# A change to a kernel

A Trainium2 kernel in raw Bass. Each change is traced through the code before it is run; then its result is given, and at the end why.

## The inputs

From the reference program:

~~~python
kernel_name = 'mk_adaln_d1_jaxref_r8_700f6c'
~~~

The reference program's inputs, by name, type and shape:

~~~text
L0_attn_hidden_states: float32 [4, 1024, 128]
L0_attn_Wqkv: float32 [384, 128]
L0_attn_bqkv: float32 [384]
L0_attn_Wd: float32 [128, 128]
L0_attn_bd: float32 [128]
L0_ffn_Wq: float32 [512, 128]
L0_ffn_keys: float32 [4, 128, 2, 64]
L0_ffn_down_embed: float32 [2048, 128]
L0_ffn_up_embed: float32 [2048, 128]
L0_ffn_Wg: float32 [512, 128]
L0_ffn_Wu: float32 [512, 128]
L0_ffn_Wd: float32 [128, 512]
L0_c: float32 [4, 128]
L0_wmod: float32 [128, 768]
~~~

## The kernel

This version passes the check below. Parts that the changes do not touch are left out, as marked.

~~~python
import concourse.bass as bass
from concourse import mybir
from contextlib import ExitStack
F32 = mybir.dt.float32
BF16 = mybir.dt.bfloat16
U32 = mybir.dt.uint32
ALU = mybir.AluOpType
ACT = mybir.ActivationFunctionType
AX = mybir.AxisListType
B, S, D = 4, 1024, 128
P = 128
NI = S // P
H, HD = 16, 8
G2 = H // 2
SCALE = HD ** -0.5
EPS = 1e-5
INTER, RH, NKEY, NEXP, TOPK = 512, 4, 128, 2048, 8
# ... lines 18 to 20 left out
KR = 48
NCH = NEXP // NKEY
PICKS = RH * TOPK
NT = PICKS
QT = 4
# ... lines 26 to 28 left out
C_ID, C_MASK, C_BONES = 0, P, 2 * P
C_COS = C_BONES + H
C_SIN = C_COS + S
C_DZ = C_SIN + S
C_IOTA = C_DZ + HD + 1
C_GRP = C_IOTA + NKEY
C_ALL = C_GRP + P // NT
def constants():
    import numpy as np
    c = np.zeros((P, C_ALL), np.float32)
    c[:, C_ID:C_ID + P] = np.eye(P)
    c[:, C_MASK:C_MASK + P] = np.triu(np.full((P, P), BIG), 1)
    row = np.arange(P)
    hh, d, g2 = row // 64, row // 8 % 8, row % 8
    c[row, C_BONES + 2 * g2 + hh] = 1.0
    t = np.arange(S, dtype=np.float32)
    cos, sin = np.cos(t), np.sin(t)
    c[:, C_COS:C_COS + S] = np.where(d[:, None] < 2, cos[None], 1.0)
    c[:, C_SIN:C_SIN + S] = np.where(d[:, None] == 0, -sin[None], np.where(d[:, None] == 1, sin[None], 0.0))
    c[:, C_DZ + HD] = 1.0
# ... lines 49 to 51 left out
def adaln_block(nc, x, wqkv, bqkv, wd, bd, wq, keys, down, up, wg, wu, wd2, cc, wmod, cst_in, out):
    ctx = ExitStack()
    with ctx:
        def sb(name, shape, dt=F32, at=ctx):
            return at.enter_context(nc.sbuf_tensor(name, shape, dt))
        def sem(name):
            return ctx.enter_context(nc.semaphore(name))
        def dram(name, shape, dt):
            return nc.dram_tensor(name, shape, dt, kind="Internal").ap()
        qs_d = dram("qs_d", [B, 2, KR, G2, S], BF16)
        ks_d = dram("ks_d", [B, 2, KR, G2, S], BF16)
        ed_d = dram("ed_d", [4, P, G2, 2, P], F32)
        dT_d = dram("dT_d", [P, NCH, D], F32)
        cst = sb("cst", [P, C_ALL])
        mod = sb("mod", [P, B, 6, D])
        wT = sb("wT", [P, 24, D])
# ... lines 68 to 82 stand in the diff
            "xa_ld", "xr_ld", "tab_ld",
            "ac_ready", "at_ps", "at_sb", "y_ps", "h2_ready", "var2", "sd2", "h2T_ps", "h2T_sb", "gu_ps", "sg", "act",
            "mlp_ps", "q_ps", "q_sb", "sim_ps", "sim_red", "sub_ready", "ex_ready",
            "hot_y", "r_ready", "w_ps", "g_ready", "su_ps", "su_sb", "acc_ps", "out_ready", "out_st",
            "dve", "passed_dve", "passed_pe", "passed_pool")
        s = {n: sem(n) for n in names}
        def link(eng, ins, own, count):
            count[0] += 1
            ins.then_inc(own, 1)
            eng.wait_ge(own, count[0])
        def run(parts):
            for _ in parts:
                pass
        def wait_alone(eng, what, value, passed):
            eng.wait_ge(s[what], value)
            eng.sem_inc(s[passed], 1)
        att = ExitStack()
        kall = sb("kall", [P, B, G2, S], BF16, at=att)
        ldg = sb("ldg", [P, B, NI, H], at=att)
        identb = sb("identb", [P, P], BF16, at=att)
        maskb = sb("maskb", [P, P], BF16, at=att)
        mx = sb("mx", [P, G2, P], BF16, at=att)
        qa = sb("qa", [P, 2, 2, G2, P], BF16, at=att)
        prep = ExitStack()
        xin = sb("xin", [P, B, NI, D], at=prep)
        stage = sb("stage", [P, 5, S], at=prep)
# ... lines 109 to 114 stand in the diff
        sc = sb("sc", [P, B], at=prep)
        scb = sb("scb", [P, B, P], at=prep)
        tmpm = sb("tmpm", [P, B, D], at=prep)
        st = sb("st", [P, NI, 6], at=prep)
        mv = sb("mv", [P, NI, 2], at=prep)
        sd = sb("sd", [P, NI], at=prep)
        rs = sb("rs", [P, NI], at=prep)
        hn = sb("hn", [P, NI, D], at=prep)
        wm = hn[:, 0:6, :].rearrange("p m d -> p (m d)")
        hT = sb("hT", [P, S], at=prep)
        t1, t2, qf, kf, prod = (stage[:, k, :] for k in range(5))
        over = ExitStack()
        dT = sb("dT", [P, NCH, D], at=over)
        over.close()
        qkp = sb("qkp", [P, 2, 3, S], BF16, at=prep)
        prep.close()
        qm = sb("qm", [P, 2, 2, G2, P], BF16, at=att)
        ed = sb("ed", [P, 4, G2, 2, P], at=att)
        et = sb("et", [P, 2, 8, P], at=att)
        mraw = sb("mraw", [P, 2, 2, G2, 2], at=att)
        mfin = sb("mfin", [P, G2, 2], at=att)
        esub = sb("esub", [P, 2, 2, H], at=att)
        es = sb("es", [P, 2, 2, H], at=att)
        rts = sb("rts", [P, 4, P], at=att)
        rsb = sb("rsb", [P, 2, 2, H, HD + 1], at=att)
        rdn = sb("rdn", [P, 2, 2 * H], at=att)
        rdb = sb("rdb", [P, NB], at=att)
        rn = sb("rn", [P, 2, 2, H, HD], at=att)
        rr = sb("rr", [P, 2, H, HD], at=att)
        xb = cst[:, C_COS:C_COS + 2 * NB * NB].rearrange("p (e j i) -> p e j i", e=2, j=NB)
        zb = sb("zb", [P, NB, NB], at=att)
        tb = sb("tb", [P, NB, NB], at=att)
        vt = sb("vt", [P, 2 * H, NB], at=att)
# ... lines 148 to 191 left out
        def block_of(s_):
            return s_ // 2
        def batch(s_, bb):
            return 2 * (s_ % 2) + bb
# ... lines 196 to 202 left out
        for s_ in range(STEPS):
# ... lines 204 to 238 left out
        for s_ in range(STEPS):
# ... lines 240 to 256 left out
        for s_ in range(STEPS):
# ... lines 258 to 292 left out
        at = 0
        for ss in range(STEPS - 1):
            at = max(at, next(g_ for g_ in range(LAST) if (ss, 1) in back_at[g_]) + 1)
            begin_at[at] = ss
            if block_of(ss + 1) <= 2:
                room = first[ss + 1] + len(chunks_of(ss + 1)) - at
                quota = -(-NOPS // room)
            else:
                quota = 3 if block_of(ss + 1) > 3 else 4
# ... lines 302 to 308 left out
            elif block_of(ss + 1) <= 2:
                latest = first[ss + 2] - 1
            else:
                latest = slot(ss + 2, 0, 2 * block_of(ss + 2))
            behind = 1 if block_of(ss + 1) > 2 else 0
            for k in range(7):
                groups_at[min(at + behind + k, latest)].append((ss, k))
        rT = pb[3][:, 0:512].rearrange("p (g n) -> p g n", g=4)
        solver = pb[3][:, 512:1024].rearrange("p (w b h d) -> p w b h d", w=2, b=2, h=H)
        px = solver[:, 0]
        pacc = solver[:, 1]
        def tile_of(c, e):
            at = c if e == 0 else (c + 2) % NC
            return slice(at * NB, (at + 1) * NB)
        def parity(view, e):
            return view.rearrange("p b (g e) d -> p b g e d", e=2)[:, :, :, e, :]
# ... lines 325 to 330 stand in the diff
        def spread_w(q):
            return pb[2][:, (q % 2) * 512:(q % 2) * 512 + 512].rearrange("p (j c g) -> p j c g", g=P // NT, c=NCH)
        def acc(i):
            return pb[3][:, (i % 2) * 512:(i % 2) * 512 + B * D].rearrange("p (b d) -> p b d", b=B)
# ... lines 335 to 350 stand in the diff
            ld(wnat[:, 16:20, :], wd2.rearrange("p (t d) -> p t d", d=P))
            kn = wnat[:, 20:24, :].rearrange("k (q m) (e n) -> k q m e n", q=2, e=2)
# ... lines 353 to 387 stand in the diff
            for s_ in range(STEPS):
                if s_ + 2 < STEPS:
                    sp.wait_ge(s["qm_ready"], 2 * s_ + 2)
                    load_qa(s_ + 2)
                for bb in range(2):
                    sp.wait_ge(s["ed_masked"], 2 * s_ + bb + 1)
                    sp.dma_start(ed_d[edn(s_, bb)], ed[:, edn(s_, bb), :, :, :]).then_inc(s[ed_st[bb]], 16)
                if s_ >= 2:
                    sp.wait_ge(s["z_ready"], s_ - 1)
                for bb in range(2):
                    sp.wait_ge(s[ed_st[bb]], 16 * (s_ + 1))
                    for c in range(NC):
                        sp.dma_start(xb[c * NB + bb * H:c * NB + (bb + 1) * H, s_ % 2, :, :],
                                     ed_d[edn(s_, bb), c * NB:(c + 1) * NB, :, :, c * NB:(c + 1) * NB].rearrange("j g e i -> (g e) j i")
                                     ).then_inc(s[x_ld[s_ % 2]], 16)
            sp.wait_ge(s["e_lg"], CHUNKS)
            for b in range(B):
                sp.dma_start(xs[:, b, 0:1, :], x[b, 0:P].rearrange("(i p) d -> p i d", p=P)).then_inc(s["xa_ld"], 16)
            sp.wait_ge(s["dT_st"], 16)
            sp.dma_start(down_s[:, :, :], dT_d).then_inc(s["tab_ld"], 16)
            sp.dma_start(up_s[:, :, :], up.rearrange("(c p) d -> p c d", p=P)).then_inc(s["tab_ld"], 16)
            for b in range(B):
                sp.dma_start(xs[:, b, 1:NI, :], x[b, P:S].rearrange("(i p) d -> p i d", p=P)).then_inc(s["xr_ld"], 16)
            for i in range(NI):
                sp.wait_ge(s["out_ready"], i + 1)
                sp.dma_start(out[:, i * P:(i + 1) * P, :].rearrange("b p d -> p b d"), xs[:, :, i, :]).then_inc(s["out_st"], 16)
            sp.wait_ge(s["out_st"], 16 * NI)
# ... lines 415 to 428 stand in the diff
                link(g, ins, s["pool_link"], n)
            def clear_inverse(ss):
                if ss:
                    g.wait_ge(s["z_ready"], ss)
                lk(nc.gpsimd.memset(zb[:, :, :], 0.0))
                nc.gpsimd.memset(zb[:, :, :].rearrange("p k i -> p (k i)")[:, 0:NB * NB:NB + 1], 1.0).then_inc(s["zb_ready"], 1)
            def mask(s_, bb):
                wait_alone(g, "exp_done", chunk(s_, bb, 1) + 1, "passed_pool")
                block_ed = ed[:, edn(s_, bb), :, :, :]
                nc.gpsimd.affine_select(out=block_ed, in_=block_ed, compare_op=ALU.is_ge, fill=zero, base=0,
                                        pattern=[[0, G2], [0, 2], [1, P]], channel_multiplier=-1).then_inc(s["ed_masked"], 1)
            def scaled(ss):
# ... lines 441 to 443 left out
                nc.gpsimd.tensor_tensor(xb[:, par, :, :], xb[:, par, :, :], rdb[:, :].unsqueeze(1).broadcast_to([P, NB, NB]), ALU.mult).then_inc(s["xb_ready"], 1)
            def right_side(ss):
                i, pr, par = block_of(ss), ss % 2, ss % 2
                to = rn[:, par, :, :, :]
                g.wait_ge(s["es_ready"], ss + 1)
                if ss >= 2:
                    g.wait_ge(s["px_done"], 4 * (ss - 1))
                lk(nc.gpsimd.tensor_tensor(to, a_all[:, 2 * pr:2 * pr + 2, i, :, 0:HD], es[:, par, :, :].unsqueeze(3).broadcast_to([P, 2, H, HD]), ALU.mult))
                g.wait_ge(s["r_evac"], 2 * ss + 2)
                lk(nc.gpsimd.tensor_tensor(to, to, rsb[:, par, :, :, 0:HD], ALU.add))
                g.wait_ge(s["rd_ready"], ss + 1)
                nc.gpsimd.tensor_tensor(to, to, rdn[:, par, :].rearrange("p (b h) -> p b h", b=2).unsqueeze(3).broadcast_to([P, 2, H, HD]), ALU.mult).then_inc(s["rn_ready"], 1)
            for s_ in range(STEPS):
                mask(s_, 0)
                mask(s_, 1)
                clear_inverse(s_)
                scaled(s_)
# ... lines 461 to 496 stand in the diff
                src = turn_bank("e", k)[:, :].rearrange("p (e k i) -> p e k i", e=2, k=4)
                if n < 2:
                    if n == 0 and s_ >= 2:
                        a.wait_ge(s["acc_done"], 3 * (s_ - 1))
                    dst = ed[:, edn(s_, bb), 4 * n:4 * n + 4, :, :].rearrange("p k e i -> p e k i")
                else:
                    m = off(s_, bb, n)
                    if m >= 2:
                        a.wait_ge(s[used_by[m - 2][0]], used_by[m - 2][1])
                    dst = et[:, m % 2, :, :].rearrange("p (e k) i -> p e k i", e=2)
                nc.scalar.activation(dst, src, ACT.Exp, scale=SCALE).then_inc(s["exp_done"], 1)
            def diagonal_weights(s_):
                a.wait_ge(s["mx_ready"], 2 * s_ + 2)
                if s_ >= 2:
                    a.wait_ge(s["rn_ready"], s_ - 1)
                nc.scalar.activation(es[:, s_ % 2, :, :], esub[:, s_ % 2, :, :], ACT.Exp, scale=SCALE).then_inc(s["es_ready"], 1)
            def sums_out(g_):
                for s_, bb in r_at[g_]:
# ... lines 515 to 517 left out
                    nc.scalar.activation(rts[:, :, :].rearrange("p g n -> p (g n)"), pb[3][:, 0:512], ACT.Copy).then_inc(s["rT_sb"], 1)
            def sums_back(g_):
                for s_, bb in back_at[g_]:
# ... lines 521 to 523 left out
                    nc.scalar.activation(rsb[:, s_ % 2, bb, :, :].rearrange("p h d -> p (h d)"), turn_bank("r", 2 * s_ + bb)[:, 0:H * (HD + 1)], ACT.Copy).then_inc(s["r_evac"], 1)
            def solved(ss, c):
                i, pr = block_of(ss), ss % 2
                rows = slice(c * NB, (c + 1) * NB)
                a.wait_ge(s["px_done"], 4 * ss + c + 1)
                for e in range(2):
                    done = nc.scalar.activation(parity(a_all[rows, 2 * pr:2 * pr + 2, i, :, 0:HD], e), parity(px[tile_of(c, e), :, :, :], e), ACT.Copy)
# ... lines 531 to 535 left out
            def turn_attention(i):
                nc.scalar.activation(ac.rearrange("p b (h d) -> p b h d", d=HD), a_all[:, :, i, :, 0:HD], ACT.Copy).then_inc(s["ac_ready"], 1)
                a.wait_ge(s["at_ps"], i + 1)
                nc.scalar.activation(aT.rearrange("p b n -> p (b n)"), pb[0][:, 0:512], ACT.Copy).then_inc(s["at_sb"], 1)
            def turn_normed(i):
# ... lines 541 to 543 left out
                nc.scalar.activation(h2T[:, :, :].rearrange("p b n -> p (b n)"), pb[0][:, 0:512], ACT.Copy).then_inc(s["h2T_sb"], 1)
# ... lines 545 to 550 left out
            def queries(i):
                for c in range(4):
                    a.wait_ge(s["q_ps"], 4 * i + c + 1)
                    nc.scalar.activation(qT[:, c, :, :].rearrange("p b n -> p (b n)"), pb[0][:, (c % 2) * 512:(c % 2) * 512 + 512], ACT.Copy).then_inc(s["q_sb"], 1)
# ... lines 555 to 557 left out
            def expert_gates(i):
                if i:
                    a.wait_ge(s["acc_ps"], i)
                for c in range(NCH):
                    a.wait_ge(s["su_ps"], NCH * i + c + 1)
# ... lines 563 to 586 left out
            for i in range(NI):
                if i + 1 < NI:
                    turn_normed(i + 1)
                    gates(i + 1)
                    queries(i + 1)
                    expert_gates(i + 1)
                    selection(i + 1)
                if i + 2 < NI:
                    turn_attention(i + 2)
# ... lines 596 to 649 stand in the diff
                if k:
                    if jobs[k - 1][0] == "unit":
                        pe.wait_ge(s["max_red"], units_of[k])
                    else:
                        pe.wait_ge(s["qm_ready"], turns_of[k])
                if kind == "turn":
                    pe.wait_ge(s["mx_ready"], turns_of[k] + 1)
                    for g2 in range(G2):
                        last = mm(pb[0][:, g2 * P:(g2 + 1) * P], mx[:, g2, :], identb[:, :], start=True, stop=True)
                    last.then_inc(s["mT_done"], 1)
                    return
# ... lines 661 to 667 stand in the diff
                last_block = c0 + w == (i + 1) * P
                for m in range(count):
                    for hh in range(2):
                        place = pb[0][:, hh * 512 + m * w:hh * 512 + (m + 1) * w]
                        last = mm(place, qa[64 * hh:64 * hh + KR, par, bb, g0 + m, :], kall[64 * hh:64 * hh + KR, batch(s_, bb), g0 + m, c0:c0 + w],
                                  start=True, stop=not last_block, skip_group_check=True)
                if last_block:
                    for m in range(count):
                        for hh in range(2):
                            last = mm(pb[0][:, hh * 512 + (m + 1) * w - P:hh * 512 + (m + 1) * w], identb[:, :], maskb[:, :], start=False, stop=True, skip_group_check=True)
                last.then_inc(s["max_lg"], 1)
            def scores(which):
                s_, bb, n = chunk_list[which]
                i, par = block_of(s_), s_ % 2
                if n == 0 or n == 2:
                    pe.wait_ge(s["qm_ready"], 2 * s_ + bb + 1)
                bank_free(pe, "e", which)
                to = turn_bank("e", which)
                for k, g2, hh, j in blocks(i, n):
                    last = mm(to[:, k * P:(k + 1) * P], kall[64 * hh:64 * hh + KR + 2, batch(s_, bb), g2, j * P:(j + 1) * P],
                              qm[64 * hh:64 * hh + KR + 2, par, bb, g2, :], start=True, stop=True)
                last.then_inc(s["e_lg"], 1)
            def sums_back(g_):
                for s_, bb in back_at[g_]:
                    pe.wait_ge(s["rT_sb"], 2 * s_ + bb + 1)
                    bank_free(pe, "r", 2 * s_ + bb)
                    to = turn_bank("r", 2 * s_ + bb)[:, 0:H * (HD + 1)].rearrange("p (g q d) -> p g q d", g=4, q=4)
                    for g4 in range(4):
                        last = mm(to[:, g4], rts[:, g4, :], pick, start=True, stop=True)
                    last.then_inc(s["rn_ps"], 1)
            started = set()
            def weighted_sums(g_):
                for s_, bb, n, ends in sums_at[g_]:
                    i = block_of(s_)
# ... lines 702 to 751 left out
            def attention_out(i):
                pe.wait_ge(s["ac_ready"], i + 1)
                if i:
                    pe.wait_ge(s["su_sb"], NCH * i)
# ... lines 756 to 770 left out
            def gates(i, cs=range(4)):
                pe.wait_ge(s["h2T_sb"], i + 1)
                for c in cs:
# ... lines 774 to 776 left out
                    mm(pair(c)[:, 512:1024], wT[:, 12 + c, :], hx, start=True, stop=True).then_inc(s["gu_ps"], 1)
            def queries(i):
                pe.wait_ge(s["act"], 4 * i + 4)
                for c in range(4):
                    if c >= 2:
                        pe.wait_ge(s["q_sb"], 4 * i + c - 1)
                    mm(pb[0][:, (c % 2) * 512:(c % 2) * 512 + 512], wT[:, 4 + c, :], hx, start=True, stop=True).then_inc(s["q_ps"], 1)
# ... lines 784 to 801 left out
            def expert_gates(i):
                pe.wait_ge(s["sim_red"], 4 * i + 4)
                for c in range(NCH):
                    if c >= 2:
                        pe.wait_ge(s["su_sb"], NCH * i + c - 1)
                    mm(pb[0][:, (c % 2) * 512:(c % 2) * 512 + 512], down_s[:, c, :], hx, start=True, stop=True).then_inc(s["su_ps"], 1)
# ... lines 808 to 875 left out
            for i in range(NI):
                more = i + 1 < NI
                run(spread(i, 0))
                if more:
                    turn_normed(i + 1)
                between(spread(i, 1), expert_sum(i, 0))
                if more:
                    gates(i + 1)
                between(spread(i, 2), expert_sum(i, 1))
                if more:
# ... lines 886 to 890 left out
                if more:
# ... lines 892 to 894 left out
                if more:
                    expert_gates(i + 1)
                if i + 2 < NI:
                    attention_out(i + 2)
        @block.vector
        def _(v):
            V = nc.vector
            n = [0]
            def lk(ins):
                link(v, ins, s["dve"], n)
# ... lines 905 to 914 stand in the diff
                bsrc = wrow[0:1, qk * D:(qk + 1) * D].rearrange("p (g e d) -> p e d g", g=G2, e=2)
                for w in range(2):
                    dst = wp[:, 2 * qk + w, :].rearrange("p (e d g) -> p e d g", e=2, g=G2)
                    bdst = brow[0:1, 2 * qk + w, :].rearrange("p (e d g) -> p e d g", e=2, g=G2)
# ... lines 919 to 940 stand in the diff
                lk(V.tensor_scalar(mod[:, :, m, :], mod[:, :, m, :], 0.0, 2.0, ALU.is_ge, ALU.mult))
                lk(V.tensor_scalar(mod[:, :, m, :], mod[:, :, m, :], -1.0, None, ALU.add))
# ... lines 943 to 999 stand in the diff
                if kind == "turn":
                    run(meanwhile)
                    v.wait_ge(s["mT_done"], turns_of[k] + 1)
                    V.tensor_tensor(qm[:, par, bb, :, :].rearrange("p g n -> p (g n)"), qa[:, par, bb, :, :].rearrange("p g n -> p (g n)"), pb[0][:, :],
                                    ALU.add).then_inc(s["qm_ready"], 1)
                    return
                g0, count, c0, w = max_units(s_)[u]
                for _ in range(3):
                    next(meanwhile, None)
                v.wait_ge(s["max_lg"], units_of[k] + 1)
                V.reduce_max(mraw[:, bb, :, g0:g0 + count, c0 // 512], pb[0][:, :].rearrange("p (e n) -> p e n", e=2)[:, :, 0:count * w].rearrange("p e (m n) -> p e m n", n=w),
                             AX.X).then_inc(s["max_red"], 1)
                if u < len(max_units(s_)) - 1:
                    return
                v.wait_ge(s["max_red"], units_of[k] + 1)
# ... lines 1015 to 1020 left out
                if 2 * s_ + bb:
                    v.wait_ge(s["mT_done"], 2 * s_ + bb)
                lk(V.tensor_scalar(mrow[:, :, :, KR], mf, -1.0, None, ALU.mult))
                lk(V.scalar_tensor_tensor(mrow[:, :, :, KR + 1], mf, -1.0, mrow[:, :, :, KR], ALU.mult, ALU.subtract))
                eb = esub[:, par, bb, :].rearrange("p (g e) -> p g e", e=2)
                lb = ldg[:, batch(s_, bb), i, :].rearrange("p (g e) -> p g e", e=2)
                if s_ >= 2:
                    v.wait_ge(s["es_ready"], s_ - 1)
                lk(V.tensor_tensor(eb, lb, mrow[:, :, :, KR], ALU.add))
                V.tensor_tensor(eb, eb, mrow[:, :, :, KR + 1], ALU.add).then_inc(s["mx_ready"], 1)
            def begin_inverse(ss):
# ... lines 1032 to 1038 left out
                v.sem_inc(s["rd_ready"], 1)
                lk(V.transpose(rdb[:, :], rdn[:, par, :]))
                v.wait_ge(s["dve"], n[0])
                v.sem_inc(s["rdb_ready"], 1)
            def inverse(ss):
# ... lines 1044 to 1046 left out
                for j in range(NB - 1):
                    w, u = NB - 1 - j, j + 1
                    v.wait_ge(s["dve"], n[0])
                    V.tensor_tensor(tb[:, 0:u, 0:w], xb[:, par, j:j + 1, u:].broadcast_to([P, u, w]),
                                    zb[:, 0:u, j:j + 1].broadcast_to([P, u, w]), ALU.mult).then_inc(s["dve"], 1)
# ... lines 1052 to 1054 left out
                    V.tensor_tensor(zb[:, 0:u, u:], zb[:, 0:u, u:], tb[:, 0:u, 0:w], ALU.add).then_inc(s["dve"], 1)
# ... lines 1056 to 1062 left out
            def next_rows(ss, c):
# ... lines 1064 to 1069 left out
                V.tensor_tensor(rr[rows, :, :, :], rr[rows, :, :, :], rn[rows, par, :, :, :], ALU.add).then_inc(s["rr_ready"], 1)
            def attention_out(i):
# ... lines 1072 to 1076 left out
                for t in range(B):
                    V.bn_stats(st2[:, t, :], xs[:, t, i, :]).then_inc(s["dve"], 1)
                n[0] += B
                v.wait_ge(s["dve"], n[0])
                for t in range(B):
                    V.bn_aggr(mv2[:, t, :], st2[:, t, :]).then_inc(s["dve"], 1)
                n[0] += B
                v.wait_ge(s["dve"], n[0])
                V.tensor_scalar(rs2[:, :], mv2[:, :, 1], EPS, None, ALU.add).then_inc(s["var2"], 1)
            def normed(i):
                v.wait_ge(s["sd2"], i + 1)
                lk(V.reciprocal(rs2[:, :], sd2[:, :]))
                for t in range(B):
                    V.tensor_scalar(h2[:, t, :], xs[:, t, i, :], mv2[:, t, 0:1], rs2[:, t:t + 1], ALU.subtract, ALU.mult).then_inc(s["dve"], 1)
# ... lines 1091 to 1093 left out
                V.tensor_tensor(h2[:, :, :], h2[:, :, :], mod[:, :, 3, :], ALU.add).then_inc(s["h2_ready"], 1)
            def gates(i):
                for c in range(4):
                    v.wait_ge(s["sg"], 4 * i + c + 1)
                    V.tensor_tensor(hid[:, c, :, :].rearrange("p b n -> p (b n)"), sg[:, c % 2, :], pair(c)[:, 512:1024], ALU.mult).then_inc(s["act"], 1)
# ... lines 1099 to 1115 left out
            def selection(i):
# ... lines 1117 to 1129 left out
                V.tensor_tensor(wsub[:, :, :], scs[:, :, :], scs[:, :, 0:1].broadcast_to([P, TH, TOPK]), ALU.subtract).then_inc(s["sub_ready"], 1)
# ... lines 1131 to 1163 left out
            def one_hots(i, t):
# ... lines 1165 to 1175 left out
                V.tensor_tensor(hoty[:, m % 2, :, :].rearrange("p j (k e) -> p j k e", e=4), iy4[:, mine, :].unsqueeze(2).broadcast_to(keys),
                                iotab[:, :].rearrange("p (k e) -> p k e", e=4).unsqueeze(1).broadcast_to(keys), ALU.is_equal).then_inc(s["hot_y"], 1)
                yield
                for part in range(3):
                    V.tensor_tensor(r4[:, part, m % 2, :, :, :], hotx[:, :, :, :], w4[:, part, mine, :].unsqueeze(2).broadcast_to(shape), ALU.mult).then_inc(s["r_ready"], 1)
                    yield
            def weigh(i, t):
                if t == 0:
                    v.wait_ge(s["su_sb"], NCH * (i + 1))
                for k in range(QT):
                    q = QT * (B * i + t) + k
                    part = su[:, :, t, :].rearrange("p c (g j) -> p c g j", j=NT)[:, :, :, k * (NT // QT):(k + 1) * (NT // QT)]
                    v.wait_ge(s["w_ps"], q + 1)
                    V.tensor_tensor(part, part, spread_w(q).rearrange("p j c g -> p c g j"), ALU.mult).then_inc(s["g_ready"], 1)
# ... lines 1190 to 1195 left out
            def finish(i):
                v.wait_ge(s["acc_ps"], i + 1)
                lk(V.tensor_tensor(tf, acc(i), mod[:, :, 5, :], ALU.mult))
                V.tensor_tensor(xs[:, :, i, :], xs[:, :, i, :], tf, ALU.add).then_inc(s["out_ready"], 1)
# ... lines 1200 to 1248 left out
            for i in range(NI):
                more = i + 1 < NI
# ... lines 1251 to 1282 left out
~~~

## The check

Each version is built for the chip and then run in the instruction-level simulator with its race detector on. The run must end, and the outputs must be finite and agree with the reference within bounds. A version can fail by a data race, a semaphore race, a deadlock, NaN or inf, wrong values, a read of memory that it has not written, or a refusal by the build. The simulator fills memory that was never written with NaN and refuses most reads of bytes that still belong to an earlier tile.

## Change 1, to the kernel above

~~~diff
--- before.py
+++ after.py
@@ -68,15 +68,16 @@
         bdrow = sb("bdrow", [1, 2, D])
         bdp = sb("bdp", [1, 3, D], BF16)
         onesb = sb("onesb", [1, P], BF16)
+        onesk = sb("onesk", [2, S], BF16)
         ones1 = sb("ones1", [1, P])
         a_all = sb("a_all", [P, B, NI, H, HD + 1])
         ident = cst[:, C_ID:C_ID + P]
         pb = [ctx.enter_context(nc.psum_tensor(f"pb{i}", [P, 1024], F32)) for i in range(4)]
         names = (
-            "w_in", "c_ready", "wt_ps", "wt_sb", "silu_c", "scb", "mod_ps", "mod_sb", "setup_dve", "pool_c", "bias_ps",
-            "h_ready", "hT_ps", "hT_sb", "var_ready", "sd_ready", "proj", "rope", "parts", "parts_st", "prod_ready",
+            "w_first", "w_in", "c_ready", "wt_ps", "wt_sb", "silu_c", "scb", "mod_ps", "mod_sb", "setup_dve", "bias_ps", "bcol_sb",
+            "h_ready", "hT_ps", "hT_sb", "var_ready", "sd_ready", "proj", "rope", "parts", "q_st0", "q_st1", "k_st0", "k_st1", "prod_ready",
             "ld_ps", "ld_sb", "v_ps", "v_sb", "dT_st",
-            "ka_ld", "kb_ld", "q_ld0", "q_ld1", "max_lg", "max_red", "mx_ready", "mT_done", "qm_ready", "es_ready",
+            "k1_ld", "ka_ld0", "ka_ld1", "kb_ld", "q_ld0", "q_ld1", "max_lg", "max_red", "mx_ready", "mT_done", "qm_ready", "es_ready",
             "e_lg", "exp_done", "av_done", "ed_masked", "ed_st0", "ed_st1", "x_ld0", "x_ld1",
             "r_done", "rT_sb", "rn_ps", "r_evac",
             "rd_ready", "rdb_ready", "xb_ready", "zb_ready", "pool_link", "rn_ready", "z_ready", "px_done", "acur", "acc_done", "rr_ready",
@@ -109,6 +110,7 @@
         wnat = stage[:, :, :].rearrange("p f (t d) -> p (f t) d", d=D)
         wrow = sb("wrow", [1, 3 * D], at=prep)
         brow = sb("brow", [1, 4, P], at=prep)
+        wvp = sb("wvp", [1, 3, 4, D], BF16, at=prep)
         wp = sb("wp", [P, 4, P], at=prep)
         bcol = sb("bcol", [P, 4], at=prep)
         cT = sb("cT", [P, B], at=prep)
@@ -325,6 +327,8 @@
         pick = ident.rearrange("p (q n) -> p q n", q=4)[:, :, 0:HD + 1]
         q_ld = ("q_ld0", "q_ld1")
         x_ld = ("x_ld0", "x_ld1")
+        parts_st = (("q_st0", "q_st1"), ("k_st0", "k_st1"))
+        ka_ld = ("ka_ld0", "ka_ld1")
         ed_st = ("ed_st0", "ed_st1")
         def edn(s_, bb):
             return 2 * (s_ % 2) + bb
@@ -335,16 +339,21 @@
         def pair(c):
             return pb[1 - c % 2]
         block = ctx.enter_context(nc.Block())
-        NSETUP_IN = [0]
+        setup_in = {"w_first": 0, "w_in": 0}
         @block.sync
         def _(sp):
-            w = s["w_in"]
-            def ld(dst, src):
-                sp.dma_start(dst, src).then_inc(w, 16)
-                NSETUP_IN[0] += 1
-            ld(cst[:, :], cst_in)
-            ld(wnat[:, 0:3, :], wqkv.rearrange("(t p) d -> p t d", p=P))
-            ld(wnat[:, 3, :], wd)
+            def ld(dst, src, group="w_in"):
+                sp.dma_start(dst, src).then_inc(s[group], 16)
+                setup_in[group] += 1
+            with nc.allow_non_contiguous_dma(reason="512 elements"):
+                ld(cT[:, :], cc.rearrange("b k -> k b"), "w_first")
+            ld(cst[:, 0:C_COS], cst_in[:, 0:C_COS], "w_first")
+            ld(wnat[:, 0:3, :], wqkv.rearrange("(t p) d -> p t d", p=P), "w_first")
+            ld(wnat[:, 3, :], wd, "w_first")
+            ld(wm, wmod, "w_first")
+            ld(wrow[:, :], bqkv.rearrange("(a n) -> a n", a=1), "w_first")
+            ld(bdrow[:, 0, :], bd.rearrange("(a n) -> a n", a=1), "w_first")
+            ld(xin[:, 0, :, :], x[0].rearrange("(i p) d -> p i d", p=P), "w_first")
             ld(wnat[:, 4:8, :], wq.rearrange("(t p) d -> p t d", p=P))
             ld(wnat[:, 8:12, :], wg.rearrange("(t p) d -> p t d", p=P))
             ld(wnat[:, 12:16, :], wu.rearrange("(t p) d -> p t d", p=P))
@@ -353,35 +362,39 @@
             for h in range(RH):
                 ld(kn[:, :, h // 2, h % 2, :], keys[h])
             ld(wnat[:, 24:24 + NCH, :], down.rearrange("(c p) d -> p c d", p=P))
-            ld(wrow[:, :], bqkv.rearrange("(a n) -> a n", a=1))
-            ld(bdrow[:, 0, :], bd.rearrange("(a n) -> a n", a=1))
-            with nc.allow_non_contiguous_dma(reason="512 elements"):
-                ld(cT[:, :], cc.rearrange("b k -> k b"))
-            ld(wm, wmod)
-            for b in range(B):
+            ld(cst[:, C_COS:C_ALL], cst_in[:, C_COS:C_ALL])
+            for b in range(1, B):
                 ld(xin[:, b, :, :], x[b].rearrange("(i p) d -> p i d", p=P))
+            sp.wait_ge(s["c_ready"], 2)
+            for hh in range(2):
+                sp.dma_start(kall[64 * hh + KR:64 * hh + KR + 2, :, :, :].rearrange("p b g n -> p (b g) n"),
+                             onesk[:, :].unsqueeze(1).broadcast_to([2, B * G2, S])).then_inc(s["k1_ld"], 16)
             sp.wait_ge(s["wt_sb"], (24 + NCH) // 4)
             sp.dma_start(dT_d, dT[:, :, :]).then_inc(s["dT_st"], 16)
-            sp.sem_inc(s["parts_st"], 16)
-            with sp.Fori(0, B) as b:
+            def load_qa(s_):
+                i = block_of(s_)
+                for bb in range(2):
+                    for hh in range(2):
+                        sp.dma_start(qa[64 * hh:64 * hh + KR, s_ % 2, bb, :, :], qs_d[batch(s_, bb), hh, :, :, i * P:(i + 1) * P]).then_inc(s[q_ld[s_ % 2]], 16)
+            def load_pair(pr):
+                sp.wait_ge(s[parts_st[0][pr]], 16 * 24)
+                load_qa(pr)
+                sp.wait_ge(s[parts_st[1][pr]], 16 * 24)
+                for bb in range(2):
+                    b = batch(pr, bb)
+                    for hh in range(2):
+                        sp.dma_start(kall[64 * hh:64 * hh + KR, b, :, 0:P], ks_d[b, hh, :, :, 0:P]).then_inc(s[ka_ld[pr]], 16)
+            for b in range(B):
                 for qk, dst, order in ((0, qs_d, (0, 0, 1, 1, 0, 2)), (1, ks_d, (0, 1, 0, 1, 2, 0))):
                     sp.wait_ge(s["parts"], 2 * b + qk + 1)
                     for hh in range(2):
                         for r, part in enumerate(order):
                             sp.dma_start(dst[b, hh, r * HD:(r + 1) * HD, :, :].rearrange("d g s -> (d g) s"),
-                                         qkp[64 * hh:64 * hh + 64, qk, part, :]).then_inc(s["parts_st"], 16)
-            sp.wait_ge(s["parts_st"], 16 * 24 * B + 16)
-            sp.wait_ge(s["pool_c"], 1)
-            def load_qa(s_):
-                i = block_of(s_)
-                for bb in range(2):
-                    for hh in range(2):
-                        sp.dma_start(qa[64 * hh:64 * hh + KR, s_ % 2, bb, :, :], qs_d[batch(s_, bb), hh, :, :, i * P:(i + 1) * P]).then_inc(s[q_ld[s_ % 2]], 16)
-            load_qa(0)
-            for b in range(B):
-                for hh in range(2):
-                    sp.dma_start(kall[64 * hh:64 * hh + KR, b, :, 0:P], ks_d[b, hh, :, :, 0:P]).then_inc(s["ka_ld"], 16)
-            load_qa(1)
+                                         qkp[64 * hh:64 * hh + 64, qk, part, :]).then_inc(s[parts_st[qk][b // 2]], 16)
+                    if (b, qk) == (2, 0):
+                        sp.wait_ge(s["c_ready"], 5)
+                        load_pair(0)
+            load_pair(1)
             for b in range(B):
                 for hh in range(2):
                     sp.dma_start(kall[64 * hh:64 * hh + KR, b, :, P:S], ks_d[b, hh, :, :, P:S]).then_inc(s["kb_ld"], 16)
@@ -415,14 +428,10 @@
         @block.gpsimd
         def _(g):
             nc.gpsimd.memset(ones1[:, :], 1.0).then_inc(s["c_ready"], 1)
+            nc.gpsimd.memset(onesk[:, :], 1.0).then_inc(s["c_ready"], 1)
             nc.gpsimd.memset(a_all[:, :, :, :, :], 1.0).then_inc(s["c_ready"], 1)
             nc.gpsimd.memset(mx[:, :, :], 0.0).then_inc(s["c_ready"], 1)
             nc.gpsimd.memset(qa[:, :, :, :, :], 0.0).then_inc(s["c_ready"], 1)
-            for hh in range(2):
-                g.wait_ge(s["c_ready"], 4 + hh)
-                nc.gpsimd.memset(kall[64 * hh + 32:64 * hh + 64, :, :, :], 1.0).then_inc(s["c_ready"], 1)
-            g.wait_ge(s["c_ready"], 6)
-            g.sem_inc(s["pool_c"], 1)
             zero = g.to_reg(0.0)
             n = [0]
             def lk(ins):
@@ -461,36 +470,41 @@
                 right_side(s_)
         @block.scalar
         def _(a):
-            a.wait_ge(s["w_in"], 16 * NSETUP_IN[0])
+            a.wait_ge(s["w_first"], 16 * setup_in["w_first"])
             nc.scalar.activation(sc[:, :], cT[:, :], ACT.Silu).then_inc(s["silu_c"], 1)
-            for n in range((24 + NCH) // 4):
+            def weights_turned(n):
                 a.wait_ge(s["wt_ps"], n + 1)
                 to = wT[:, 4 * n:4 * n + 4, :] if n < 6 else dT[:, 4 * n - 24:4 * n - 20, :]
                 nc.scalar.activation(to, pb[n % 4][:, 0:512].rearrange("p (t d) -> p t d", d=D), ACT.Copy).then_inc(s["wt_sb"], 1)
-            for b in range(B):
-                a.wait_ge(s["mod_ps"], b + 1)
-                nc.scalar.activation(mod[:, b, :, :].rearrange("p m d -> p (m d)"), pb[b][:, 0:768], ACT.Copy).then_inc(s["mod_sb"], 1)
             def deviations(b):
                 a.wait_ge(s["var_ready"], b + 1)
                 nc.scalar.activation(sd[:, :], rs[:, :], ACT.Sqrt).then_inc(s["sd_ready"], 1)
             def turned(b):
                 a.wait_ge(s["hT_ps"], b + 1)
                 nc.scalar.activation(hT[:, :], pb[0][:, :], ACT.Copy).then_inc(s["hT_sb"], 1)
-            def values(b, more):
-                if more:
+            def values(b):
+                a.wait_ge(s["v_ps"], b + 1)
+                nc.scalar.activation(a_all[:, b, :, :, 0:HD].rearrange("p i h d -> p (i h) d"), pb[3][:, :].rearrange("p (m d) -> p m d", d=HD), ACT.Copy).then_inc(s["v_sb"], 1)
+            def diagonal_logits(b):
+                a.wait_ge(s["ld_ps"], b + 1)
+                nc.scalar.activation(ldg[:, b, :, :].rearrange("p i h -> p (i h)"), pb[0][:, 0:NI * H], ACT.Copy).then_inc(s["ld_sb"], 1)
+            weights_turned(0)
+            for b in range(B):
+                a.wait_ge(s["mod_ps"], b + 1)
+                nc.scalar.activation(mod[:, b, :, :].rearrange("p m d -> p (m d)"), pb[b][:, 0:768], ACT.Copy).then_inc(s["mod_sb"], 1)
+            deviations(0)
+            a.wait_ge(s["w_in"], 16 * setup_in["w_in"])
+            for n in range(1, (24 + NCH) // 4):
+                weights_turned(n)
+            a.wait_ge(s["c_ready"], 5)
+            turned(0)
+            for b in range(B):
+                if b + 1 < B:
                     deviations(b + 1)
-                a.wait_ge(s["v_ps"], b + 1)
-                nc.scalar.activation(a_all[:, b, :, :, 0:HD].rearrange("p i h d -> p (i h) d"), pb[0][:, :].rearrange("p (m d) -> p m d", d=HD), ACT.Copy).then_inc(s["v_sb"], 1)
-                if more:
+                values(b)
+                if b + 1 < B:
                     turned(b + 1)
-                a.wait_ge(s["ld_ps"], b + 1)
-                nc.scalar.activation(ldg[:, b, :, :].rearrange("p i h -> p (i h)"), pb[3][:, 0:NI * H], ACT.Copy).then_inc(s["ld_sb"], 1)
-            a.wait_ge(s["c_ready"], 4)
-            deviations(0)
-            turned(0)
-            with a.Fori(0, B - 1) as b:
-                values(b, True)
-            values(B - 1, False)
+                diagonal_logits(b)
             def exponents(k):
                 s_, bb, n = chunk_list[k]
                 a.wait_ge(s["e_lg"], k + 1)
@@ -596,54 +610,73 @@
         @block.tensor
         def _(pe):
             mm = nc.tensor.matmul
-            pe.wait_ge(s["w_in"], 16 * NSETUP_IN[0])
-            for n in range((24 + NCH) // 4):
-                if n >= 4:
-                    pe.wait_ge(s["wt_sb"], n - 3)
+            pe.wait_ge(s["w_first"], 16 * setup_in["w_first"])
+            def turn_weights(n):
                 for t in range(4):
                     last = mm(pb[n % 4][:, t * P:(t + 1) * P], wnat[:, 4 * n + t, :], ident, start=True, stop=True)
                 last.then_inc(s["wt_ps"], 1)
+            turn_weights(0)
             pe.wait_ge(s["scb"], 1)
-            pe.wait_ge(s["wt_sb"], (24 + NCH) // 4)
+            pe.wait_ge(s["wt_sb"], 1)
             for b in range(B):
                 mm(pb[b][:, 0:512], scb[:, b, :], wm[:, 0:512], start=True, stop=True)
                 mm(pb[b][:, 512:768], scb[:, b, :], wm[:, 512:768], start=True, stop=True).then_inc(s["mod_ps"], 1)
-            pe.wait_ge(s["c_ready"], 4)
+            pe.wait_ge(s["w_in"], 16 * setup_in["w_in"])
+            for n in range(1, (24 + NCH) // 4):
+                if n < 4:
+                    pe.wait_ge(s["mod_sb"], n + 1)
+                else:
+                    pe.wait_ge(s["wt_sb"], n - 3)
+                turn_weights(n)
+            pe.wait_ge(s["c_ready"], 5)
             pe.wait_ge(s["setup_dve"], 1)
-            pe.wait_ge(s["mod_sb"], B)
+            pe.wait_ge(s["wt_sb"], (24 + NCH) // 4)
             for n in range(4):
                 last = mm(pb[3][:, n:n + 1], brow[0:1, n, :], ones1[0:1, 0:1], start=True, stop=True)
             last.then_inc(s["bias_ps"], 1)
             def turn(b):
                 pe.wait_ge(s["h_ready"], b + 1)
+                if b >= 2:
+                    pe.wait_ge(s["ld_sb"], b - 1)
                 for t in range(NI):
                     last = mm(pb[0][:, t * P:(t + 1) * P], hn[:, t, :], ident, start=True, stop=True)
                 last.then_inc(s["hT_ps"], 1)
-            def project(b, more):
-                pe.wait_ge(s["hT_sb"], b + 1)
+            def project(b, qk):
+                if qk == 0:
+                    pe.wait_ge(s["hT_sb"], b + 1)
+                if b or qk:
+                    pe.wait_ge(s["rope"], 2 * (2 * b + qk))
+                for w in range(2):
+                    for half in range(2):
+                        last = mm(pb[1 + w][:, half * 512:(half + 1) * 512], wp[:, 2 * qk + w, :], hT[:, half * 512:(half + 1) * 512], start=True, stop=True)
+                last.then_inc(s["proj"], 1)
+            def values(b):
+                if b:
+                    pe.wait_ge(s["v_sb"], b)
+                else:
+                    pe.wait_ge(s["bcol_sb"], 1)
+                for half in range(2):
+                    for part in range(3):
+                        mm(pb[3][:, half * 512:(half + 1) * 512], onesb[0:1, :], wvp[0:1, part, :, :].rearrange("a t d -> a (t d)"), start=part == 0, stop=False, skip_group_check=True)
                 for t in range(NI):
-                    mm(pb[0][:, t * P:(t + 1) * P], hT[:, t * P:(t + 1) * P], wT[:, 2, :], start=True, stop=False)
-                    last = mm(pb[0][:, t * P:(t + 1) * P], ones1[0:1, :], wrow[0:1, 2 * D:3 * D], start=False, stop=True)
+                    last = mm(pb[3][:, t * P:(t + 1) * P], hT[:, t * P:(t + 1) * P], wT[:, 2, :], start=False, stop=True, skip_group_check=True)
                 last.then_inc(s["v_ps"], 1)
-                for qk in range(2):
-                    if qk:
-                        pe.wait_ge(s["rope"], 2 * b + 1)
-                    for w in range(2):
-                        for half in range(2):
-                            last = mm(pb[1 + w][:, half * 512:(half + 1) * 512], wp[:, 2 * qk + w, :], hT[:, half * 512:(half + 1) * 512], start=True, stop=True)
-                    last.then_inc(s["proj"], 1)
-                pe.wait_ge(s["v_sb"], b + 1)
-                if more:
-                    turn(b + 1)
+            def diagonal_logits(b):
                 pe.wait_ge(s["prod_ready"], b + 1)
                 for t in range(NI):
-                    last = mm(pb[3][:, t * H:(t + 1) * H], prod[:, t * P:(t + 1) * P], cst[:, C_BONES:C_BONES + H], start=True, stop=True)
+                    last = mm(pb[0][:, t * H:(t + 1) * H], prod[:, t * P:(t + 1) * P], cst[:, C_BONES:C_BONES + H], start=True, stop=True)
                 last.then_inc(s["ld_ps"], 1)
-                pe.wait_ge(s["ld_sb"], b + 1)
             turn(0)
-            with pe.Fori(0, B - 1) as b:
-                project(b, True)
-            project(B - 1, False)
+            project(0, 0)
+            for b in range(B):
+                values(b)
+                project(b, 1)
+                if b + 1 < B:
+                    turn(b + 1)
+                    project(b + 1, 0)
+                diagonal_logits(b)
+            pe.wait_ge(s["ld_sb"], B)
+            pe.wait_ge(s["rope"], 4 * B)
             def max_job(k):
                 kind, s_, bb, u = jobs[k]
                 i, par = block_of(s_), s_ % 2
@@ -661,7 +694,9 @@
                 if u == 0 and bb == 0:
                     pe.wait_ge(s[q_ld[par]], 64 * (s_ // 2 + 1))
                     if s_ == 0:
-                        pe.wait_ge(s["ka_ld"], 16 * 2 * B)
+                        pe.wait_ge(s["k1_ld"], 32)
+                    if s_ < 2:
+                        pe.wait_ge(s[ka_ld[s_]], 16 * 4)
                     if s_ == 2:
                         pe.wait_ge(s["kb_ld"], 16 * 2 * B)
                 g0, count, c0, w = max_units(s_)[u]
@@ -905,10 +940,34 @@
             def restart():
                 v.sem_clear(s["dve"])
                 n[0] = 0
-            v.wait_ge(s["w_in"], 16 * NSETUP_IN[0])
-            v.wait_ge(s["c_ready"], 4)
-            V.tensor_copy(identb[:, :], ident)
-            lk(V.tensor_copy(maskb[:, :], cst[:, C_MASK:C_MASK + P]))
+            def after(ins):
+                ins.then_inc(s["dve"], 1)
+                n[0] += 1
+            def settled():
+                v.wait_ge(s["dve"], n[0])
+            def statistics(b):
+                for t in range(NI):
+                    after(V.bn_stats(st[:, t, :], xin[:, b, t, :]))
+                settled()
+                for t in range(NI):
+                    after(V.bn_aggr(mv[:, t, :], st[:, t, :]))
+                settled()
+                V.tensor_scalar(rs[:, :], mv[:, :, 1], EPS, None, ALU.add).then_inc(s["var_ready"], 1)
+            def normalise(b):
+                v.wait_ge(s["sd_ready"], b + 1)
+                lk(V.reciprocal(rs[:, :], sd[:, :]))
+                if b:
+                    v.wait_ge(s["hT_ps"], b)
+                for t in range(NI):
+                    after(V.tensor_scalar(hn[:, t, :], xin[:, b, t, :], mv[:, t, 0:1], rs[:, t:t + 1], ALU.subtract, ALU.mult))
+                settled()
+                lk(V.tensor_tensor(hn[:, :, :], hn[:, :, :], mod[:, b, 1:2, :].broadcast_to([P, NI, D]), ALU.mult))
+                V.tensor_tensor(hn[:, :, :], hn[:, :, :], mod[:, b, 0:1, :].broadcast_to([P, NI, D]), ALU.add).then_inc(s["h_ready"], 1)
+            v.wait_ge(s["w_first"], 16 * setup_in["w_first"])
+            after(V.memset(onesb[:, :], 1.0))
+            v.wait_ge(s["silu_c"], 1)
+            V.tensor_copy(scb[:, :, :], sc[:, :].unsqueeze(2).broadcast_to([P, B, P])).then_inc(s["scb"], 1)
+            statistics(0)
             v.wait_ge(s["wt_sb"], 1)
             for qk in range(2):
                 src = wT[:, qk, :].rearrange("p (g e d) -> p e d g", g=G2, e=2)
@@ -919,22 +978,27 @@
                     for dd, ss in ((dst, src), (bdst, bsrc)):
                         for e in range(2):
                             if w == 0:
-                                lk(V.tensor_copy(dd[:, e], ss[:, e]))
+                                after(V.tensor_copy(dd[:, e], ss[:, e]))
                             else:
-                                lk(V.tensor_copy(dd[:, e, 2:8], ss[:, e, 2:8]))
-                                lk(V.tensor_copy(dd[:, e, 0], ss[:, e, 1]))
-                                lk(V.tensor_copy(dd[:, e, 1], ss[:, e, 0]))
-            lk(V.memset(onesb[:, :], 1.0))
+                                after(V.tensor_copy(dd[:, e, 2:8], ss[:, e, 2:8]))
+                                after(V.tensor_copy(dd[:, e, 0], ss[:, e, 1]))
+                                after(V.tensor_copy(dd[:, e, 1], ss[:, e, 0]))
+            settled()
+            vrow = (wrow[0:1, 2 * D:3 * D], wrow[0:1, 0:D])
             for part in range(3):
+                after(V.tensor_copy(wvp[:, part, :, :], vrow[part % 2].unsqueeze(1).broadcast_to([1, 4, D])))
                 lk(V.tensor_copy(bdp[:, part, :], bdrow[:, part % 2, :]))
                 if part < 2:
+                    after(V.tensor_tensor(vrow[(part + 1) % 2], vrow[part % 2], wvp[:, part, 0, :], ALU.subtract))
                     lk(V.tensor_tensor(bdrow[:, (part + 1) % 2, :], bdrow[:, part % 2, :], bdp[:, part, :], ALU.subtract))
             v.sem_inc(s["setup_dve"], 1)
-            v.wait_ge(s["silu_c"], 1)
-            V.tensor_copy(scb[:, :, :], sc[:, :].unsqueeze(2).broadcast_to([P, B, P])).then_inc(s["scb"], 1)
             v.wait_ge(s["mod_sb"], B)
             for m in (1, 4):
-                lk(V.tensor_scalar(mod[:, :, m, :], mod[:, :, m, :], 1.0, None, ALU.add))
+                after(V.tensor_scalar(mod[:, :, m, :], mod[:, :, m, :], 1.0, None, ALU.add))
+            settled()
+            normalise(0)
+            after(V.tensor_copy(identb[:, :], ident))
+            after(V.tensor_copy(maskb[:, :], cst[:, C_MASK:C_MASK + P]))
             for m in (2, 5):
                 lk(V.tensor_scalar(tmpm[:, :, :], mod[:, :, m, :], -1.0, 0.25, ALU.mult, ALU.max))
                 lk(V.tensor_tensor(tmpm[:, :, :], tmpm[:, :, :], mod[:, :, m, :], ALU.max))
@@ -943,57 +1007,36 @@
                 lk(V.tensor_tensor(mod[:, :, m, :], mod[:, :, m, :], tmpm[:, :, :], ALU.mult))
             v.wait_ge(s["bias_ps"], 1)
             lk(V.tensor_copy(bcol[:, :], pb[3][:, 0:4]))
-            def normalise(b, later=True):
-                for t in range(NI):
-                    V.bn_stats(st[:, t, :], xin[:, b, t, :]).then_inc(s["dve"], 1)
-                n[0] += NI
-                v.wait_ge(s["dve"], n[0])
-                for t in range(NI):
-                    V.bn_aggr(mv[:, t, :], st[:, t, :]).then_inc(s["dve"], 1)
-                n[0] += NI
-                v.wait_ge(s["dve"], n[0])
-                V.tensor_scalar(rs[:, :], mv[:, :, 1], EPS, None, ALU.add).then_inc(s["var_ready"], 1)
-                v.wait_ge(s["sd_ready"], b + 1)
-                lk(V.reciprocal(rs[:, :], sd[:, :]))
-                if later:
-                    v.wait_ge(s["hT_ps"], b)
-                for t in range(NI):
-                    V.tensor_scalar(hn[:, t, :], xin[:, b, t, :], mv[:, t, 0:1], rs[:, t:t + 1], ALU.subtract, ALU.mult).then_inc(s["dve"], 1)
-                n[0] += NI
-                v.wait_ge(s["dve"], n[0])
-                lk(V.tensor_tensor(hn[:, :, :], hn[:, :, :], mod[:, b, 1:2, :].broadcast_to([P, NI, D]), ALU.mult))
-                V.tensor_tensor(hn[:, :, :], hn[:, :, :], mod[:, b, 0:1, :].broadcast_to([P, NI, D]), ALU.add).then_inc(s["h_ready"], 1)
-            def rotate_split(b, more):
-                restart()
-                if more:
+            v.sem_inc(s["bcol_sb"], 1)
+            v.wait_ge(s["w_in"], 16 * setup_in["w_in"])
+            v.wait_ge(s["c_ready"], 5)
+            v.wait_ge(s["dT_st"], 16)
+            for b in range(B):
+                if b + 1 < B:
+                    statistics(b + 1)
                     normalise(b + 1)
                 for qk, res in ((0, qf), (1, kf)):
                     v.wait_ge(s["proj"], 2 * b + qk + 1)
-                    V.scalar_tensor_tensor(t1[:, :], pb[1][:, :], bcol[:, 2 * qk:2 * qk + 1], cst[:, C_COS:C_COS + S], ALU.add, ALU.mult).then_inc(s["dve"], 1)
-                    V.scalar_tensor_tensor(t2[:, :], pb[2][:, :], bcol[:, 2 * qk + 1:2 * qk + 2], cst[:, C_SIN:C_SIN + S], ALU.add, ALU.mult).then_inc(s["dve"], 1)
-                    n[0] += 2
-                    v.wait_ge(s["dve"], n[0])
+                    V.scalar_tensor_tensor(t1[:, :], pb[1][:, :], bcol[:, 2 * qk:2 * qk + 1], cst[:, C_COS:C_COS + S], ALU.add, ALU.mult).then_inc(s["rope"], 1)
+                    V.scalar_tensor_tensor(t2[:, :], pb[2][:, :], bcol[:, 2 * qk + 1:2 * qk + 2], cst[:, C_SIN:C_SIN + S], ALU.add, ALU.mult).then_inc(s["rope"], 1)
+                    v.wait_ge(s["rope"], 2 * (2 * b + qk + 1))
                     lk(V.tensor_tensor(res[:, :], t1[:, :], t2[:, :], ALU.add))
-                    v.sem_inc(s["rope"], 1)
-                    if qk == 0:
-                        v.wait_ge(s["parts_st"], 16 * 24 * b + 16)
+                    if b:
+                        v.wait_ge(s[parts_st[qk][(b - 1) // 2]], 16 * 12 * (1 + (b - 1) % 2))
                     lk(V.tensor_copy(qkp[:, qk, 0, :], res[:, :]))
                     lk(V.tensor_tensor(t1[:, :], res[:, :], qkp[:, qk, 0, :], ALU.subtract))
                     lk(V.tensor_copy(qkp[:, qk, 1, :], t1[:, :]))
                     V.tensor_tensor(qkp[:, qk, 2, :], t1[:, :], qkp[:, qk, 1, :], ALU.subtract).then_inc(s["parts"], 1)
                     v.wait_ge(s["parts"], 2 * b + qk + 1)
+                if b:
+                    v.wait_ge(s["ld_ps"], b)
                 V.tensor_tensor(prod[:, :], qf[:, :], kf[:, :], ALU.mult).then_inc(s["prod_ready"], 1)
-                v.wait_ge(s["prod_ready"], b + 1)
+            v.wait_ge(s["prod_ready"], B)
             restart()
-            v.wait_ge(s["dT_st"], 16)
-            normalise(0, False)
-            with v.Fori(0, B - 1) as b:
-                rotate_split(b, True)
-            rotate_split(B - 1, False)
-            mrow = mx[:, :, :].rearrange("p g (e c) -> p g e c", e=2)
-            restart()
+            v.wait_ge(s["v_sb"], B)
             v.wait_ge(s["ld_sb"], B)
             lk(V.memset(pb[3][:, 0:512], 0.0))
+            mrow = mx[:, :, :].rearrange("p g (e c) -> p g e c", e=2)
             def max_job(k, meanwhile):
                 kind, s_, bb, u = jobs[k]
                 i, par = block_of(s_), s_ % 2
~~~

### Trace

**Step 1. The diff, in order.**
- Names: adds `onesk` [2,1024] BF16. Semaphores `w_first`, `bcol_sb`, `k1_ld`, `q_st0/1`, `k_st0/1` and `ka_ld0/1` come in; `parts_st`, `pool_c` and `ka_ld` go out.
- `wvp` [1,3,4,128] BF16 joins `prep`.
- SP: loads split in two groups; rows 48-49 and 112-113 of `kall` filled by DMA; `Fori` unrolled; `load_pair(0)` moved to (2,0).
- Pool: `kall` memsets dropped, `onesk` memset added.
- ACT, PE: setup reordered; values move to `pb[3]`, logits to `pb[0]`.
- `max_job`: waits `k1_ld` and `ka_ld[s_]`.
- V: statistics and normalise split; `rope` counts 2 per projection.

**Step 2. Space.** Outer buffers: 9844+12288+12288+1024+768+256+2048+512+18432 = 57460 bytes. `att` before `prep`: 65536+2048+256+256+2048+8192 = 78336. `prep` with `qkp`: 70512. The sum is 206308, against about 208 KiB. It fits by about 6.5 KiB. The later branch grows only by `onesk`; its full total lies in omitted lines.

**Step 3. Load groups.** Eight DMAs increment `w_first` and every reader waits for all eight. `cst[:, 0:C_COS]` holds identity, mask and bones. Cos and sin come under `w_in`, which V awaits before the rotation. No early reader remains.

**Step 4. Rows of ones.** `c_ready` reaches 2 when `ones1` and `onesk` are done, both on Pool. The source [2,32,1024] repeats by step 0, which the Trainium skill allows for a DMA source. Are rows 50-63, no longer set, read? Maxima read 48 rows and scores `KR + 2` = 50, so no. `pe.wait_ge(s["k1_ld"], 32)` precedes every score on PE.

**Step 5. Setup PSUM.** Weight group 1 into `pb[1]` waits `mod_sb` 2, group 3 waits 4, group 4 into `pb[0]` waits `wt_sb` 1, and group 9 waits 6. Modulation in `pb[0]` follows `wt_sb` 1. Bias into `pb[3]` follows `wt_sb` 10. `hn` aliases `wm`: `normalise(0)` writes it after `mod_sb` 4, which follows the matmuls that read `wm`.

**Step 6. Value bias.** `wvp` part 0 is bf16(v); the residual goes to `wrow[0:D]`, then back. Is the q bias still needed there? The copies to `brow` end at `settled()`, before the loop. Each `lk` waits for the whole `dve` count, so the paired `after` is covered. In `values`, part 0 has `start=True` over a whole 512-column bank; later matmuls add where bits are set. Three bf16 parts keep nearly all fp32 bits. `setup_dve` orders `wvp` and `onesb` before PE.

**Step 7. Batch loop, b=0.** PE runs values(0) after `bcol_sb`, so the `pb[3]` bias has been read. project(0,1) waits `rope` 2, turn(1) waits `h_ready` 2, project(1,0) waits `hT_sb` 2 and `rope` 4, then logits(0) enter `pb[0]`, already emptied by `turned(1)`. ACT's `turned(1)` overwrites `hT` after `hT_ps` 2; TensorE matmuls complete in program order, so project(0,1) has read it.

**Step 8. b=1 and b=3.** turn(2) waits `ld_sb` 1, so logits(0) have left `pb[0]`. values(1) waits `v_sb` 1. At b=3 no turn follows; logits(3) then `ld_sb` 4 and `rope` 16 precede the maxima. For a cycle: V's `normalise(b+1)` needs `deviations(b+1)`, which on ACT follows logits(b-1). Those need prod(b-1), earlier on V, and project(b,0), whose `rope` 4b is also earlier. No cycle.

**Step 9. Removed `prod_ready` wait.** Does V rewrite `qf` while the product still reads it? At b=3, `t1` and `t2` are issued after the product and V waits on their `rope` counts before writing `qf`. The vector queue is strict FIFO, so the product is done by then. `prod` itself waits `ld_ps`.

**Step 10. `qkp` and DRAM counts.** Each qk and batch gives 12×16 = 192. At b=1 V waits 192 on `q_st0`, at b=2 384, at b=3 192 on `q_st1`. A later batch's DMAs are issued only after the `parts` that follow that wait, so no foreign increment counts. `load_pair(0)` waits 384 on `q_st0` and `k_st0`, and `c_ready` 5 covers the `qa` memset. `load_pair(1)` waits both others. `ka_ld` gets four increments of 16, matching `16 * 4`.

**Step 11. Reuse of `prep` space.** The old full `parts_st` wait before `load_qa(0)` is gone. By offset from the start of `prep`, `qkp` occupies about 58224-70512 and `zb` about 57792-61888, so they overlap. Can `clear_inverse(0)` write `zb` while batch 3's q parts still stream out? Its order comes only through `mask(0, 1)`, which awaits `exp_done` 4. If PE's job for step 1, `u == 0 and bb == 0`, is issued before scores of chunk 3, then `ka_ld[1]` follows `load_pair(1)`, hence `q_st1` and `k_st1` at 384, and the order holds. Chunk 4 needs `qm_ready` of step 1, so that first job must sit near chunks 0-3. The deciding schedule lines are left out. `tb` in the inverse consumes `xb`, loaded by SP after `load_pair(1)`, so it is ordered.

**Step 12. Remaining.** `restart()` follows an `lk`-settled count and `prod_ready` 4. The `pb[3]` memset waits `v_sb` 4 and `ld_sb` 4. `identb` and `maskb` are settled by the next `lk`. `a_all` writes follow ACT's `c_ready` 5.

**Step 13. Weighing.** No printed line fails. The riskiest new access is the `zb` memset over `qkp`; `pe.wait_ge(s[ka_ld[s_]], 16 * 4)` at step 1 closes it if it is issued before chunk 3, which the need for step 1 at chunk 4 makes likely. The forecast is a pass, with a data race as the alternative.

Verdict before the run: it passes the check (chance of passing: 69 in 100).

### Result

The version failed with a data race.

~~~text
PsumBankConflict: PSUM bank conflict (core 0): PE WRITE(pb0) and the earlier Activation READ(pb0) both use PSUM bank 0, partitions 0-31, and nothing orders them: the earlier instruction is Activation instruction #29 and engine PE is only synchronized with Activation instructions through #28.
Prior Instruction I-965 : ACT Activation wait:S[ld_ps]>=3 out=[dt.float32@ldg_set+256:[[512, 128], [1, 128]]] in=[dt.float32@pb0_set:[[1024, 128], [1, 128]], 0, 1, 0] func=ActivationFunctionType.Copy  update:S[ld_sb]++1
Current Instruction I-2939 :  PE Matmult wait:S[prod_ready]>=4 out=[dt.float32@pb0_set:[[1024, 128], [1, 16]]] in=[dt.float32@cst_set+256:[[2461, 128], [1, 16]], dt.float32@stage_set+4096:[[5120, 128], [1, 128]]] start_tensor_calc=True stop_tensor_calc=True tile_size=(128, 128) tile_position=(0, 0) 
~~~

## Trying a fix

The message sets PE's write of logits(3) in `pb[0]` (`prod_ready` 4) against ACT's copy of logits(2) out of the same bank (`ld_ps` 3). Counted from the code, ACT #28 is `turned(3)` and #29 is that copy. PE learns of #28 through `hT_sb` 4 in `project(3, 0)`. Its last `ld_sb` wait before that write is in `turn(3)`, for 2, so by then it has not learned of #29. For b below 3 the wait in the following `turn(b + 1)` covers logits(b-1); at b=3 no turn follows. The change set this off by moving logits to `pb[0]` and dropping the trailing `pe.wait_ge(s["ld_sb"], b + 1)` of each batch. A repair can supply `ld_sb` b before logits(b). `diagonal_logits` is the place, since it covers every batch and keeps the new overlap. Other printed setup bank reuses have their waits.

~~~diff
--- before.py
+++ after.py
@@ -663,4 +663,6 @@
                 last.then_inc(s["v_ps"], 1)
             def diagonal_logits(b):
+                if b:
+                    pe.wait_ge(s["ld_sb"], b)
                 pe.wait_ge(s["prod_ready"], b + 1)
                 for t in range(NI):
~~~

At b=3 PE now waits `ld_sb` 3, the increment of ACT #29, before it writes `pb[0]`. At b=1 and 2 the earlier turn already gave that count. No cycle arises: the awaited copy needs only logits(b-1), which PE issued earlier. No space or count changes. The remaining risk is a fault hidden behind this one, chiefly the `zb` memset over `qkp` while batch 3's parts stream out, whose order rests on left-out schedule lines. A pass is more likely. Chance of passing: 77 in 100.

The patched version passed the check.

The run confirms that `ld_sb` b before logits(b) removes the reported conflict and that no other fault shows in the check; the patched version was not run on a chip. The patch cures the fault. Only the wait at b = 3 is new order; those at b = 1 and 2 repeat what the turns awaited. It gives up only the overlap of logits(3) with the copy of logits(2). A wait for `ld_sb` 3 just before `diagonal_logits(3)` in the batch loop would also do.

## Why change 1 failed

The rule, from the Trainium skill's PSUM page, is that accesses of two engines to one bank and quadrant need an order. Before the change the wait that ended each batch gave it, with the logits in `pb[3]`. The skill says an overlapping TensorE write and ScalarE read raises an error and mostly corrupts the read. Whether the two would overlap on a chip, with so much PE work between, is not run.

The trace in hindsight. Step 8 went wrong. It says "At b=3 no turn follows; logits(3) then `ld_sb` 4 and `rope` 16 precede the maxima." The missing turn was the clue, but the step checked only what follows logits(3), not what must precede them. Step 13's "No printed line fails." is false for the same reason: the unguarded write is in the printed `diagonal_logits`.

Listing the waits of the removed `project` and asking where each one went would have shown it: its closing `ld_sb` wait ran on every trip, while the one that replaced it sits in `turn`, which the last trip does not call.

The byte sums of step 2 and the counts of step 10 recount correctly. Step 11 left `zb` over `qkp` only likely ordered; the patched version leaves those lines unchanged and its run reported no conflict there.

To carry over. When a PSUM bank moves to a new user and its release wait sits inside another routine, list the bank's writes on the last trip too, and check that each one is ordered after the preceding reader on another engine, by its own wait or through earlier ones, and not only after the preceding writer.
